# A change to a kernel

A Trainium2 kernel in Tile. Each change is traced through the code before it is run; then its result is given, and at the end why.

## The inputs

From the reference program:

~~~python
kernel_name = 'mk_flamingo_gated_d1_seqx_r4_439fe1'
~~~

The reference program's inputs, by name, type and shape:

~~~text
x: float32 [8, 256, 512]
ctx_2048: float32 [8, 256, 512]
g_xattn: float32 [1]
g_ffn: float32 [1]
L0_xattn_Wq: float32 [1024, 512]
L0_xattn_Wk: float32 [512, 128]
L0_xattn_Wv: float32 [512, 128]
L0_xattn_Wsk: float32 [512, 128]
L0_xattn_Wsv: float32 [512, 128]
L0_xattn_Wo: float32 [512, 512]
L0_ffn_w_router: float32 [512, 128]
L0_ffn_w_gate: float32 [512, 2048]
L0_ffn_w_up: float32 [512, 2048]
L0_ffn_w_down: float32 [256, 512]
L0_ffn_amplitudes: float32 [128, 8, 2]
L0_ffn_expert_scale: float32 [128]
L0_ffn_shared_w_gate: float32 [512, 512]
L0_ffn_shared_w_up: float32 [512, 512]
L0_ffn_shared_w_down: float32 [512, 512]
~~~

## The kernel

This version passes the check below. Parts that the changes do not touch are left out, as marked.

~~~python
from contextlib import ExitStack
from itertools import chain
import concourse.bass as bass
import concourse.tile as tile
from concourse import mybir
from concourse._compat import with_exitstack
from concourse.masks import make_identity
F32 = mybir.dt.float32
I32 = mybir.dt.int32
AF = mybir.ActivationFunctionType
ALU = mybir.AluOpType
AX = mybir.AxisListType
P = 128
B, T, HID = 8, 256, 512
NT = T // P
NC = HID // P
H, HK, D = 32, 8, 16
G = H // HK
NPAIR = HK // 2
Q = 32
NB = T // Q
NW = 3
WIN = 64
COLS = 2 * NW * Q
NK, I = 8, 256
E, TOPK = 128, 4
SI = 512
NSI = SI // P
LN_EPS, EPS = 1e-5, 1e-8
MASKED = 1e32
# ... lines 31 to 54 left out
):
    nc = tc.nc
    const = ctx.enter_context(tc.tile_pool(name="const", bufs=1))
    one = ctx.enter_context(tc.tile_pool(name="one", bufs=1))
    two = ctx.enter_context(tc.tile_pool(name="two", bufs=2))
    three = ctx.enter_context(tc.tile_pool(name="three", bufs=3))
    four = ctx.enter_context(tc.tile_pool(name="four", bufs=4))
    small = ctx.enter_context(tc.tile_pool(name="small", bufs=4))
    PS = bass.MemoryType.PSUM
    ps_sc = ctx.enter_context(tc.tile_pool(name="ps_sc", bufs=4, space=PS))
    ps_one = ctx.enter_context(tc.tile_pool(name="ps_one", bufs=1, space=PS))
    ps_gu = ctx.enter_context(tc.tile_pool(name="ps_gu", bufs=1, space=PS))
    sums = ctx.enter_context(
        tc.tile_pool(name="sums", bufs=1, space=bass.MemoryType.DRAM)
    )
    turns = [0]
    def next_bank(name):
        turns[0] += 1
        return ps_gu.tile([P, 2, T], F32, tag=f"gu{turns[0] % 3}", name=name)
    queue = []
    given = [-1.0]
    now = [0.0]
    GAP = 0.007
    def hold():
        me = object()
        queue.append(me)
        while queue[0] is not me or now[0] < given[0] + GAP:
            yield 0.4
    def give():
        queue.pop(0)
        given[0] = now[0]
    loaded = {}
    def load(b):
        xt = three.tile([P, NT, HID], F32, tag="x", name=f"x_{b}")
        nc.sync.dma_start(xt, x[b].rearrange("(t p) d -> p t d", p=P))
        return xt
    def load_context(b):
        ctT = one.tile([P, NC, T], F32, tag="sT" if b == 1 else "ctT", name=f"ctT_{b}")
        nc.sync.dma_start(ctT, context_t[b].rearrange("(c p) t -> p c t", p=P))
        return ctT
    def weight(src, rows, cols, name, eng):
        t = const.tile([P, rows // P, cols], F32, tag=name, name=name)
        eng.dma_start(t, src.rearrange("(c p) n -> p c n", p=P))
        return t
    loaded[0] = load(0), load_context(0)
    wsk_sb = weight(wsk, HID, HK * D, "wsk", nc.scalar)
    wk_sb = weight(wk, HID, HK * D, "wk", nc.scalar)
    wq_sb = const.tile([P, 2 * NC, HID], F32, tag="wq", name="wq")
    for half, eng in enumerate((nc.scalar, nc.sync)):
        eng.dma_start(
            wq_sb[:, half * NC : (half + 1) * NC, :],
            wq[half * HID : (half + 1) * HID].rearrange("(c p) n -> p c n", p=P),
        )
    wsv_sb = weight(wsv, HID, HK * D, "wsv", nc.scalar)
    wv_sb = weight(wv, HID, HK * D, "wv", nc.sync)
    loaded[1] = load(1), load_context(1)
    ident = const.tile([P, P], F32, tag="ident", name="ident")
    make_identity(nc, ident)
    neghalf = const.tile([P, NT], F32, tag="neghalf", name="neghalf")
    nc.gpsimd.memset(neghalf, -0.5)
    def norm(xt, tiles, name):
        n = len(tiles)
        stats = small.tile([P, NT, 6], F32, tag="stats", name=f"st_{name}")
        mv = small.tile([P, NT, 2], F32, tag="mv", name=f"mv_{name}")
        for j, t in enumerate(tiles):
            nc.vector.bn_stats(stats[:, j, :], xt[:, t, :])
            nc.vector.bn_aggr(mv[:, j, :], stats[:, j, :])
        veps = small.tile([P, NT], F32, tag="veps", name=f"ve_{name}")
        nc.vector.tensor_scalar(veps[:, :n], mv[:, :n, 1], LN_EPS, None, op0=ALU.add)
        rstd = small.tile([P, NT], F32, tag="rstd", name=f"rs_{name}")
        nc.gpsimd.tensor_tensor(rstd[:, :n], veps[:, :n], neghalf[:, :n], ALU.pow)
        def normed():
            xns = []
            for j, t in enumerate(tiles):
                xn = two.tile([P, HID], F32, tag="xn", name=f"xn_{name}_{t}")
                nc.vector.tensor_scalar(
                    xn, xt[:, t, :], mv[:, j, 0:1], rstd[:, j : j + 1],
                    op0=ALU.subtract, op1=ALU.mult,
                )
                xns.append(xn)
            return xns
        return normed
    def transposed(dst, src, t, name, bank):
        pt = bank([P, NC, P], f"tr_{name}_{t}")
        for c in range(NC):
            nc.tensor.transpose(pt[:, c, :], src[:, c * P : (c + 1) * P], ident)
        return lambda: nc.scalar.copy(dst[:, :, t * P : (t + 1) * P], pt)
    first_normed = norm(loaded[0][0], range(NT), "a0")()
    rows_i = const.tile([P, 1], I32, tag="rows_i", name="rows_i")
    nc.gpsimd.iota(rows_i, pattern=[[0, 1]], base=0, channel_multiplier=1)
    odd_i = const.tile([P, 1], I32, tag="odd_i", name="odd_i")
    nc.vector.tensor_scalar(
        odd_i, rows_i, D, D.bit_length() - 1, op0=ALU.bitwise_and, op1=ALU.logical_shift_right
    )
    kmask = const.tile([P, 2], F32, tag="kmask", name="kmask")
# ... lines 150 to 153 left out
    dist = three.tile([P, NPAIR, COLS], F32, tag="pr", name="dist")[:, 0, : NW * Q]
    slope = const.tile([P, 1], F32, tag="slope", name="slope")
# ... lines 156 to 170 left out
    nbias = const.tile([P, HK, NW * Q], F32, tag="nbias", name="nbias")
# ... lines 172 to 175 left out
    vpad = const.tile([P, NT * 2, (2 * HK + 1) * D], F32, tag="vpad", name="vpad")
    nc.gpsimd.memset(vpad.rearrange("p a n -> p (a n)"), 0.0)
    vbd = const.tile([P, P // Q, NT * 2, HK, 2 * D], F32, tag="vbd", name="vbd")
    gates = const.tile([P, 2], F32, tag="gates", name="gates")
    tg = const.tile([P, 2], F32, tag="tg", name="tg")
    wo_sb = const.tile([P, 2, 2, HID], F32, tag="wo", name="wo")
    mix = const.tile([E, NK], F32, tag="mix", name="mix")
    later = {}
    def other_weights():
        nc.sync.dma_start(gates[:, 0:1], g_xattn.partition_broadcast(P))
        nc.sync.dma_start(gates[:, 1:2], g_ffn.partition_broadcast(P))
        wo_v = wo.rearrange("(c kg r) n -> c r kg n", c=4, kg=4)
        for c in range(4):
            nc.sync.dma_start(
                wo_sb[c * 32 : (c + 1) * 32].rearrange("r kh gp n -> r (kh gp) n"), wo_v[c]
            )
        amp = const.tile([E, NK, 2], F32, tag="amp", name="amp")
        nc.sync.dma_start(amp, amplitudes)
        escale = const.tile([E, 1], F32, tag="escale", name="escale")
        nc.sync.dma_start(escale, expert_scale.rearrange("(e o) -> e o", o=1))
        later["wr"] = weight(w_router, HID, E, "wr", nc.sync)
        for i in range(2):
            for g in range(1, 5):
                load_gu(i, g)
        later["wd"] = weight(w_down, I, HID, "wd", nc.sync)
        later["sd"] = weight(sw_down[SI // 2 :], SI // 2, HID, "sd", nc.sync)
        return amp, escale
    def coefficients(amp, escale):
        nc.scalar.activation(tg, gates, AF.Tanh)
        psq = const.tile([E, NK, 2], F32, tag="psq", name="psq")
        nc.gpsimd.tensor_tensor(psq, amp, amp, ALU.mult)
        nc.gpsimd.tensor_tensor(mix, psq[:, :, 0], psq[:, :, 1], ALU.add)
        msum = const.tile([E, 1], F32, tag="msum", name="msum")
        nc.vector.tensor_reduce(msum, mix, AX.X, ALU.add)
        nc.vector.tensor_scalar(msum, msum, EPS, None, op0=ALU.add)
        mrec = const.tile([E, 1], F32, tag="mrec", name="mrec")
        nc.vector.reciprocal(mrec, msum)
        nc.vector.tensor_scalar(mix, mix, mrec, escale, op0=ALU.mult, op1=ALU.mult)
        nc.vector.tensor_scalar(mix, mix, 0.5, None, op0=ALU.mult)
    wgu = {}
    PIECES = NK + 2
    HALF = HID // 2
    scratch = {
        (k, g): sums.tile(
# ... lines 220 to 224 left out
    def load_gu(i, g):
        b, k = divmod(i, PIECES)
        if b >= B or (k >= NK and g > 2):
            return
        t = two.tile(
            [P, 1 if g == 3 else 2, 2, I], F32, tag=f"w{g}", name=f"w{g}_{i}"
        )
        wgu[i, g] = t
        if k >= NK:
            src = (sw_gate if g == 1 else sw_up)[:, (k - NK) * I : (k - NK + 1) * I]
            nc.sync.dma_start(
                t.rearrange("p a c n -> p (a c) n"), src.rearrange("(c p) n -> p c n", p=P)
            )
        elif b == 0:
            src = (w_gate, w_gate, w_up, w_up)[g - 1]
            rows = slice(HALF, HID) if g in (2, 4) else slice(0, HALF)
            nc.sync.dma_start(
                t[:, 0], src[rows, k * I : (k + 1) * I].rearrange("(c p) n -> p c n", p=P)
            )
        else:
            nc.sync.dma_start(t, scratch[k, g])
    def load_down(b, ic):
        wgu[b, "sd", ic] = t = two.tile([P, 1, 2, I], F32, tag="w3", name=f"sd_{b}_{ic}")
        nc.sync.dma_start(
            t.rearrange("p a c n -> p (a c n)"), sw_down[ic * P : (ic + 1) * P, :]
        )
    def after(i, g):
        b, k = divmod(i, PIECES)
        if g < 3:
            load_gu(i + 2, g)
        elif k < NK - 2:
            load_gu(i + 2, g)
        elif g == 3:
            load_down(b, k - (NK - 2))
        else:
            load_gu((b + 1) * PIECES + k - NK + 2, g)
    AFTER, BEFORE = 1.8, 0.8
    projected = {}
    def project(b):
        def own():
            if b > 1:
                yield from hold()
        def bank(shape, name):
            if b > 1:
                return ps_one.tile(shape, F32, tag="one", name=name)
            flat = next_bank(name).rearrange("p a n -> p (a n)")
            if len(shape) == 2:
                return flat[:, : shape[1]]
            if len(shape) == 3:
                return flat.rearrange("p (a n) -> p a n", a=shape[1])
            return flat.rearrange("p (a b n) -> p a b n", a=shape[1], b=shape[2])
        def free():
            if b > 1:
                give()
        if b > 1:
            while b > 2 and b - 3 not in stored:
                yield 0.5
            loaded[b] = load(b), load_context(b)
            yield 16.0
        xt, ctT = loaded[b]
        if b == 0:
            xns = first_normed
        else:
            normed = norm(xt, range(NT), f"a{b}")
            yield 3.0
            xns = normed()
            yield 3.0
        xnT = two.tile([P, NC, T], F32, tag="xo", name=f"xnT_{b}")
        for t in range(NT):
            yield from own()
            evict = transposed(xnT, xns[t], t, f"x{b}", bank)
            yield AFTER
            evict()
            free()
            yield BEFORE
        kT = two.tile([P, 2, 2, T], F32, tag="kT", name=f"kT_{b}")
        yield from own()
        pk = bank([P, 2, T], f"pk_{b}")
        for s, (w_sb, src) in enumerate(((wsk_sb, ctT), (wk_sb, xnT))):
# ... lines 304 to 309 left out
        for par in range(2):
# ... lines 311 to 316 left out
        qT = two.tile([P, NB, G, Q], F32, tag="qT", name=f"qT_{b}")
# ... lines 318 to 333 left out
        projected[b] = kT, qT
        yield from own()
        pv = bank([P, NT, 2, HK * D], f"pv_{b}")
        for t in range(NT):
            for s, (w_sb, src) in enumerate(((wsv_sb, ctT), (wv_sb, xnT))):
                for c in range(NC):
                    nc.tensor.matmul(
                        pv[:, t, s, :], lhsT=src[:, c, t * P : (t + 1) * P], rhs=w_sb[:, c, :],
                        start=(c == 0), stop=(c == NC - 1),
                    )
            yield AFTER
        nc.scalar.copy(
            vpad[:, :, D:].rearrange("p a (k r) -> p a k r", r=2 * D)[:, :, :, :D],
            pv.rearrange("p t s (k d) -> p (t s) k d", d=D),
        )
        free()
        yield BEFORE
    def attention(b):
        kT, qT = projected.pop(b)
        oT = two.tile([P, 2, 2, T], F32, tag="xo", name=f"oT_{b}")
        groups = [
# ... lines 355 to 359 left out
        def seen(row, qb):
            return row.rearrange("p (s k) -> p s k", s=2)[:, :, max(0, NW - 1 - qb) * Q :]
        def score(i):
            par, qb0 = groups[i]
            scs = [
                ps_sc.tile([P, 2 * COLS + P], F32, tag="sc", name=f"sc_{b}_{i}_{p}")
# ... lines 366 to 379 left out
        def soften(i, j, p, scs, pr, nmax, den):
            par, qb0 = groups[i]
            part = seen(pr[:, p, :], qb0 + j)
            n = part.shape[2]
            bias = nbias[:, 2 * p + par, NW * Q - n :]
            nc.vector.tensor_tensor_reduce(
                out=part, in0=seen(scs[p][:, j * COLS : (j + 1) * COLS], qb0 + j),
                in1=bass.AP(
                    tensor=bias.tensor, offset=bias.offset,
                    ap=[list(bias.ap[0]), [0, 2], [1, n]],
                ),
                scale=1.0, scalar=3.0e38, op0=ALU.add, op1=ALU.min,
                accum_out=nmax[:, p : p + 1],
            )
            exps.append((part, nmax[:, p : p + 1], den[:, p : p + 1]))
        def exponentials():
            for part, nmax, den in exps:
                nc.scalar.activation(
                    part, part, AF.Exp, bias=nmax, scale=-1.0, accum_out=den
                )
            exps.clear()
        exps = []
        def divide(i, j, pr, den):
            rden = small.tile([P, NPAIR], F32, tag="rden", name=f"rd_{b}_{i}_{j}")
            nc.vector.reciprocal(rden, den)
            for p in range(NPAIR):
                part = seen(pr[:, p, :], groups[i][1] + j)
                nc.gpsimd.tensor_scalar(
                    part, part, rden[:, p : p + 1], 1.0, op0=ALU.mult, op1=ALU.mult
                )
        def turn(u, pr, pt):
            qb = groups[u // 2][1] + u % 2
            lo = max(0, NW - 1 - qb) * Q
            nc.vector.transpose(
                pt[:, u % 4].rearrange("p c (s k) -> p (c s) k", s=2)[:, :, lo:],
                pr.rearrange("p c (s k) -> p (c s) k", s=2)[:, :, lo:],
            )
# ... lines 417 to 442 left out
        def take(m, scs):
            par, qb0 = groups[2 * m]
            for gp in range(2):
                nc.scalar.copy(
                    oT[:, gp, par, qb0 * Q : qb0 * Q + P], scs[gp][:, 2 * COLS :]
                )
        n = len(groups)
        prs, dens, pts = {}, {}, {}
        for u in range(2 * n + 4):
            i, j = divmod(u, 2)
            if u == 1:
                for qd in range(P // Q):
                    for g in range(G):
                        at = D * (1 - g % 2)
                        nc.sync.dma_start(
                            vbd[g * Q : (g + 1) * Q, qd].rearrange("p a k r -> p a (k r)"),
                            vpad[qd * Q : (qd + 1) * Q, :, at : at + 2 * HK * D],
                        )
            m = i // 2 - 1 if i >= 3 and i % 2 else None
            if j == 0:
                if i < n:
                    scs = score(i)
                elif m is not None:
                    scs = [
                        ps_sc.tile([P, 2 * COLS + P], F32, tag="sc", name=f"sc_{b}_{i}_{p}")
# ... lines 468 to 472 left out
            if i < n:
                prs[u] = three.tile([P, NPAIR, COLS], F32, tag="pr", name=f"pr_{b}_{u}")
                nmax = small.tile([P, NPAIR], F32, tag="nmax", name=f"nm_{b}_{u}")
                dens[u] = small.tile([P, NPAIR], F32, tag="den", name=f"dn_{b}_{u}")
            yield 1.0
            for step, ps in enumerate(((0,), (1,), (2, 3))):
# ... lines 479 to 482 left out
                if step == 0 and 0 <= u - 1 < 2 * n:
                    divide((u - 1) // 2, (u - 1) % 2, prs[u - 1], dens.pop(u - 1))
                if step == 1 and 0 <= u - 2 < 2 * n:
                    k = (u - 2) // 4
                    if (u - 2) % 4 == 0:
                        pts[k] = two.tile(
# ... lines 489 to 491 left out
                if step == 1 and j == 1 and m is not None:
                    take(m, scs)
                    if m == n // 4 - 1:
                        start(tail(b, 0, oT), 0.30, total=37.0)
                if u < 2 * n + 2:
                    yield 1.0 if i < n else 0.8
        start(tail(b, 1, oT), 0.31 if b > 0 else 0.26, total=37.0)
        yield 0.1
    hTs, coef, turned = {}, {}, set()
    sides = {}
    def token_sums(b, hT):
        sT = one.tile([P, NC, T], F32, tag="sT", name=f"sT_{b}").rearrange(
            "p s (c n) -> p s c n", n=P
        )
        a11, a12 = hT[:, : NC // 2, :P], hT[:, NC // 2 :, :P]
        a21, a22 = hT[:, : NC // 2, P:], hT[:, NC // 2 :, P:]
        nc.vector.tensor_add(sT[:, 0], a21, a22)
        nc.vector.tensor_sub(sT[:, 1], sT[:, 0], a11)
        nc.vector.tensor_sub(sT[:, 2], a11, a21)
        nc.vector.tensor_sub(sT[:, 3], a12, sT[:, 1])
        return sT
    def tail(b, t, oT):
        def bank(shape, name):
            return ps_one.tile(shape, F32, tag="one", name=name)
        n = f"{b}_{t}"
        xt, _ = loaded[b]
# ... lines 518 to 521 left out
        po = bank([P, HID], f"po_{n}")
# ... lines 523 to 533 left out
        normed = norm(xt, [t], f"f{b}")
# ... lines 535 to 537 left out
        if t == 0:
            hTs[b] = two.tile([P, NC, T], F32, tag="hT", name=f"hT_{b}")
        hT = hTs[b]
        yield from hold()
        evict = transposed(hT, xn, t, f"f{b}", bank)
        yield 2.5
        evict()
        give()
        yield 2.5
        turned.add((b, t))
        if t == NT - 1 and b > 0:
            sides[b] = token_sums(b, hT)
        yield from hold()
        pl = bank([P, E], f"pl_{n}")
        for c in range(NC):
            nc.tensor.matmul(
                pl, lhsT=hT[:, c, t * P : (t + 1) * P], rhs=later["wr"][:, c, :],
                start=(c == 0), stop=(c == NC - 1),
            )
        yield 3.5
        nmax = small.tile([P, 1], F32, tag="rnm", name=f"rnm_{n}")
        nc.vector.tensor_reduce(nmax, pl, AX.X, ALU.max, negate=True)
        prob = one.tile([P, E + 4], F32, tag="prob", name=f"prob_{n}")
        nc.gpsimd.memset(prob[:, E:], -1.0)
        den = small.tile([P, 1], F32, tag="rdn", name=f"rdn_{n}")
# ... lines 563 to 565 left out
        rden = small.tile([P, 1], F32, tag="rrd", name=f"rrd_{n}")
        nc.vector.reciprocal(rden, den)
        nc.vector.tensor_scalar(prob[:, :E], prob[:, :E], rden, None, op0=ALU.mult)
        top = small.tile([P, 8], F32, tag="top", name=f"top_{n}")
        nc.vector.max(out=top, in_=prob[:, :E])
        tsum = small.tile([P, 1], F32, tag="tsum", name=f"tsum_{n}")
        nc.vector.tensor_reduce(tsum, top[:, :TOPK], AX.X, ALU.add)
        nc.vector.memset(top[:, TOPK:], -1.0)
        rest = one.tile([P, E + 4], F32, tag="rest", name=f"rest_{n}")
# ... lines 575 to 578 left out
        rts = small.tile([P, 1], F32, tag="rts", name=f"rts_{n}")
# ... lines 580 to 585 left out
        selT = one.tile([P, P], F32, tag="selT", name=f"selT_{n}")
# ... lines 587 to 593 left out
        cf = small.tile([P, NK], F32, tag="cf", name=f"cf_{n}")
        nc.vector.tensor_scalar(cf, pc, rts, None, op0=ALU.mult)
        give()
        coef[b, t] = cf
        yield 0.0
    stored = set()
    def tanh(gate, name):
        th = four.tile([P, I], F32, tag="th", name=name)
        nc.scalar.activation(th, gate, AF.Tanh, scale=0.5)
        return th
    def silu2(th, gate):
        nc.vector.scalar_tensor_tensor(
            out=th, in0=th, scalar=1.0, in1=gate, op0=ALU.add, op1=ALU.mult
        )
    def feed_forward(b):
        while b > 0 and b - 1 not in stored:
            yield 0.2
        while (b, 0) not in turned or b > 0 and b not in sides:
            yield 0.2
        hT = hTs[b]
        xt, _ = loaded[b]
        mixed = [one.tile([P, I], F32, tag=f"mixed{t}", name=f"mixed_{b}_{t}") for t in range(NT)]
        ths, ups, todo = {}, {}, []
        def mix_in(k, t):
            th = ths.pop((k, t))
            cf = coef[b, t][:, k : k + 1]
            if k == 0:
                nc.vector.tensor_scalar(mixed[t], th, cf, None, op0=ALU.mult)
            else:
                nc.vector.scalar_tensor_tensor(
                    out=mixed[t], in0=th, scalar=cf, in1=mixed[t], op0=ALU.mult, op1=ALU.add
                )
        def plain(k, t):
            i = b * PIECES + k
            w = [wgu[i, g] for g in range(1, 5)]
            pg = next_bank(f"gu_{b}_{t}_{k}")
            for j, (lower, upper) in enumerate(((w[0], w[1]), (w[2], w[3]))):
                for c in range(NC):
                    nc.tensor.matmul(
                        pg[:, j, :], lhsT=hT[:, c, t * P : (t + 1) * P],
                        rhs=(lower if c < NC // 2 else upper)[:, 0, c % (NC // 2), :],
                        start=(c == 0), stop=(c == NC - 1),
                    )
            def act():
                th = tanh(pg[:, 0, :], f"th_{b}_{t}_{k}")
                yield 0.7
                silu2(th, pg[:, 0, :])
                nc.vector.tensor_mul(th, th, pg[:, 1, :])
                ths[k, t] = th
            todo.append(act())
        def weight_sums(k):
            w = [wgu[k, g] for g in range(1, 5)]
            nc.gpsimd.tensor_sub(w[0][:, 1], w[2][:, 0], w[0][:, 0])
            nc.gpsimd.tensor_sub(w[1][:, 1], w[3][:, 0], w[0][:, 1])
            nc.gpsimd.tensor_sub(w[3][:, 1], w[1][:, 0], w[1][:, 1])
            for g in (1, 2, 4):
                nc.sync.dma_start(scratch[k, g], w[g - 1])
        def last_sum(k):
            w = [wgu[k, g] for g in range(1, 5)]
            nc.gpsimd.tensor_sub(w[2][:, 0], w[3][:, 0], w[2][:, 0])
            nc.sync.dma_start(scratch[k, 3], w[2])
        if b == 0:
            order = [(0, 0), (1, 0), (0, 1), (1, 1)]
            order += [(k, t) for k in range(2, NK) for t in range(NT)]
            for k, t in order:
                while (b, t) not in turned:
                    yield 0.2
                plain(k, t)
                cost = 3.46
                if len(todo) > 1:
                    for step in todo.pop(0):
                        yield step
                        cost -= step
                while len(ths) > 3:
                    mix_in(*next(iter(ths)))
                if t == 0:
                    weight_sums(k)
                yield cost
                if t == 1:
                    last_sum(k)
                    for g in range(1, 5):
                        after(k, g)
            for step in todo.pop():
                yield step
        else:
            sT = sides.pop(b)
            lower, upper = range(NC // 2), range(NC // 2, NC)
            sides_of = {
                1: [hT[:, c, :P] for c in lower],
                2: [hT[:, c, :P] for c in upper],
                3: [sT[:, 3, c, :] for c in lower],
                4: [hT[:, c, P:] for c in upper],
                5: [sT[:, 0, c, :] for c in lower],
                6: [sT[:, 1, c, :] for c in lower],
                7: [sT[:, 2, c, :] for c in lower],
            }
            weights_of = {1: (1, 0), 5: (1, 1), 2: (2, 0), 6: (2, 1), 7: (3, 0), 3: (4, 0), 4: (4, 1)}
        def block(k, m, dst, first=False):
            g, j = weights_of[m]
            w = wgu[b * PIECES + k, g]
            for c in range(NC // 2):
                nc.tensor.matmul(
                    dst, lhsT=sides_of[m][c], rhs=w[:, j, c, :],
                    start=(first and c == 0), stop=(c == NC // 2 - 1), skip_group_check=True,
                )
        odd, even, tiles = {}, {}, {}
        def tmp(pool, tag, k):
            t = tiles[tag, k] = pool.tile([P, I], F32, tag=tag, name=f"{tag}_{b}_{k}")
            return t
        def one_and_five(k):
            odd[k] = next_bank(f"m15_{b}_{k}")
            block(k, 1, odd[k][:, 0, :], first=True)
            block(k, 5, odd[k][:, 1, :])
            after(b * PIECES + k, 1)
        def keep_one_and_five(k):
            nc.scalar.copy(tmp(two, "u", k), odd[k][:, 0, :])
            nc.scalar.copy(tmp(two, "m5", k), odd[k][:, 1, :])
        def seven_and_six(k):
            even[k] = next_bank(f"m76_{b}_{k}")
            block(k, 7, even[k][:, 0, :], first=True)
            block(k, 6, even[k][:, 1, :])
            after(b * PIECES + k, 3)
        def keep_seven(k):
            u, m7 = tiles["u", k], tmp(two, "m7", k)
            nc.scalar.copy(m7, even[k][:, 0, :])
            yield 0.6
            nc.vector.tensor_add(u, u, even[k][:, 1, :])
            nc.gpsimd.tensor_add(m7, m7, u)
            nc.gpsimd.tensor_add(m7, m7, tiles.pop(("m5", k)))
        def two_and_three(k):
            block(k, 2, odd[k][:, 0, :])
            block(k, 3, odd[k][:, 1, :])
            after(b * PIECES + k, 2)
        def first_tile(k):
            bank = odd.pop(k)
            nc.vector.tensor_add(tmp(one, "up0", k), tiles["u", k], bank[:, 1, :])
            th = tanh(bank[:, 0, :], f"th_{b}_0_{k}")
            yield 0.6
            silu2(th, bank[:, 0, :])
            ths[k, 0] = th
        def four(k):
            block(k, 4, even[k][:, 0, :])
            after(b * PIECES + k, 4)
        def second_gate(k):
            gate = tmp(one, "gate1", k)
            nc.vector.tensor_add(gate, tiles.pop(("u", k)), even.pop(k)[:, 0, :])
            yield 0.5
            th = tanh(gate, f"th_{b}_1_{k}")
            yield 0.6
            silu2(th, gate)
            ths[k, 1] = th
        def mix_product(k, t):
            th, up = ths.pop((k, t)), tiles.pop(("m7" if t else "up0", k))
            nc.vector.scalar_tensor_tensor(
                out=th if k else mixed[t], in0=th, scalar=coef[b, t][:, k : k + 1], in1=up,
                op0=ALU.mult, op1=ALU.mult,
            )
            if k:
                nc.gpsimd.tensor_add(mixed[t], mixed[t], th)
        if b > 0:
            for k in range(NK):
                one_and_five(k)
                if k:
                    yield from first_tile(k - 1)
                yield 1.13 if k else 1.73
                if k:
                    four(k - 1)
                keep_one_and_five(k)
                if k:
                    mix_product(k - 1, 0)
                    yield 0.86
                seven_and_six(k)
                if k:
                    yield from second_gate(k - 1)
                yield 0.63 if k else 1.73
                two_and_three(k)
                if k:
                    mix_product(k - 1, 1)
                yield from keep_seven(k)
                yield 1.13
        i = b * PIECES + NK
        shT = one.tile([P, NSI, T], F32, tag="shT", name=f"shT_{b}")
        def act(ic, pg):
            th = tanh(pg[:, 0, :], f"sth_{b}_{ic}")
            yield 0.7
            silu2(th, pg[:, 0, :])
            nc.vector.scalar_tensor_tensor(
                out=shT[:, ic, :], in0=th, scalar=0.5, in1=pg[:, 1, :],
                op0=ALU.mult, op1=ALU.mult,
            )
        last = None
        for ic in range(NSI):
            pg = next_bank(f"ps_{b}_{ic}")
            for j in range(2):
                w = wgu[i + ic // 2, j + 1].rearrange("p a c n -> p (a c) n")
                for c in range(NC):
                    nc.tensor.matmul(
                        pg[:, j, :], lhsT=w[:, c, ic % 2 * P : (ic % 2 + 1) * P],
                        rhs=hT[:, c, :], start=(c == 0), stop=(c == NC - 1),
                    )
                if ic == 0 and b > 0:
                    if j == 0:
                        yield from first_tile(NK - 1)
                        yield 1.13
                        four(NK - 1)
                        mix_product(NK - 1, 0)
                        yield 0.86
                    else:
                        yield from second_gate(NK - 1)
                        yield 0.63
            if ic % 2:
                for g in range(1, 3):
                    after(i + ic // 2, g)
            cost = 3.46 if ic > 0 or b == 0 else 0.0
            if last is not None:
                yield from act(*last)
                cost -= 0.7
            last = ic, pg
            if ic == 1 and b > 0:
                mix_product(NK - 1, 1)
            for kt in list(ths) if b == 0 else ():
                mix_in(*kt)
            yield cost
            if ic == 2:
                pm = next_bank(f"pm_{b}").rearrange("p t (j n) -> p t j n", j=2)
                for t in range(NT):
                    for j in range(2):
                        nc.tensor.transpose(
                            pm[:, t, j, :], mixed[t][:, j * P : (j + 1) * P], ident
                        )
        mT = one.tile([P, NT, 2, P], F32, tag="mT", name=f"mT_{b}")
        nc.scalar.copy(mT, pm)
        late = act(*last)
        for t in range(NT):
            po = next_bank(f"pd_{b}_{t}").rearrange("p a n -> p (a n)")
            down = [wgu[b, "sd", ic].rearrange("p a c n -> p (a c n)") for ic in range(NSI // 2)]
            down += [later["sd"][:, ic, :] for ic in range(NSI // 2)]
            inner = [(shT[:, ic, t * P : (t + 1) * P], down[ic]) for ic in range(NSI)]
            inner[2:2] = [(mT[:, t, j, :], later["wd"][:, j, :]) for j in range(2)]
            cost = 5.2
            for j, (lhsT, rhs) in enumerate(inner):
                if t == 0 and j == NSI:
                    for step in late:
                        yield step
                        cost -= step
                nc.tensor.matmul(
                    po, lhsT=lhsT, rhs=rhs, start=(j == 0), stop=(j == len(inner) - 1)
                )
            if t == NT - 1:
                for k in range(2):
                    load_gu((b + 1) * PIECES + k, 3)
            yield cost
            nc.vector.scalar_tensor_tensor(
                out=xt[:, t, :], in0=po, scalar=tg[:, 1:2], in1=xt[:, t, :],
                op0=ALU.mult, op1=ALU.add,
            )
            nc.sync.dma_start(out[b, t * P : (t + 1) * P, :], xt[:, t, :])
        stored.add(b)
    EARLY, FIRST = -0.2, -0.15
    active = []
    def start(gen, length, at=None, total=8.0):
        active.append([now[0] if at is None else at, gen, length / total])
    def run(until):
        while active:
            item = min(active, key=lambda a: a[0])
            if item[0] >= until:
                return
            now[0] = item[0]
            cost = next(item[1], None)
            if cost is None:
                active.remove(item)
            else:
                item[0] += cost * item[2]
    with tc.manual_schedule():
        chunks = chain(project(0), project(1))
        while 0 not in projected:
            next(chunks)
        coef_in = other_weights()
        for k, _ in enumerate(attention(0)):
            now[0] = FIRST - 0.01 * (72 - k)
            slot, at = divmod(k, 4)
            if at == 0 or (at == 2 and slot < 9):
                next(chunks, None)
            if k == 24:
                coefficients(*coef_in)
            if at % 2 == 0 and active:
                next(active[0][1], None)
        for _ in chunks:
            pass
        now[0] = FIRST
        for b in range(B):
            if b + 1 < B:
                at = b + (EARLY if b > 0 else FIRST)
                run(at)
                start(attention(b + 1), 0.86, at=at, total=74.1)
            run(float(b) if b > 0 else -0.1)
            start(feed_forward(b), b + 1.0 - now[0], total=73.2 if b > 0 else 80.6)
            if b + 2 < B:
                start(project(b + 2), 0.62, at=b + 0.01, total=60.0)
        run(float(B + 1))
_INS = [
    "x", "ctx_2048", "g_xattn", "g_ffn",
# ... lines 896 to 900 left out
def kernel(**inputs):
# ... lines 902 to 906 left out
    for name in _INS:
# ... lines 908 to 914 left out
        args.append(
            nc.dram_tensor(f"in_{name}", a.shape, mybir.dt.from_np(a.dtype), kind="ExternalInput").ap()
        )
    args.append(nc.dram_tensor("out_0", (B, T, HID), F32, kind="ExternalOutput").ap())
# ... lines 919 to 923 left out
~~~

## The check

Each version is built for the chip and then run in the instruction-level simulator with its race detector on. The run must end, and the outputs must be finite and agree with the reference within bounds. A version can fail by a data race, a semaphore race, a deadlock, NaN or inf, wrong values, a read of memory that it has not written, or a refusal by the build. The simulator fills memory that was never written with NaN and refuses most reads of bytes that still belong to an earlier tile. Tile gives a tile its slot at its first write; tiles of one tag take their slots in the order in which the code first writes them, while other ready work may be reordered; a deadlock over slots is found when the kernel is built.

## Change 1, to the kernel above

~~~diff
--- before.py
+++ after.py
@@ -96,11 +96,16 @@
         t = const.tile([P, rows // P, cols], F32, tag=name, name=name)
         eng.dma_start(t, src.rearrange("(c p) n -> p c n", p=P))
         return t
-    loaded[0] = load(0), load_context(0)
+    x_0 = three.tile([P, NT, HID], F32, tag="x", name="x_0")
+    ctT_0 = load_context(0)
     wsk_sb = weight(wsk, HID, HK * D, "wsk", nc.scalar)
-    wk_sb = weight(wk, HID, HK * D, "wk", nc.scalar)
+    for t in range(NT):
+        nc.sync.dma_start(x_0[:, t, :], x[0, t * P : (t + 1) * P, :])
+    loaded[0] = x_0, ctT_0
     wq_sb = const.tile([P, 2 * NC, HID], F32, tag="wq", name="wq")
     for half, eng in enumerate((nc.scalar, nc.sync)):
+        if half:
+            wk_sb = weight(wk, HID, HK * D, "wk", nc.scalar)
         eng.dma_start(
             wq_sb[:, half * NC : (half + 1) * NC, :],
             wq[half * HID : (half + 1) * HID].rearrange("(c p) n -> p c n", p=P),
@@ -139,7 +144,7 @@
         for c in range(NC):
             nc.tensor.transpose(pt[:, c, :], src[:, c * P : (c + 1) * P], ident)
         return lambda: nc.scalar.copy(dst[:, :, t * P : (t + 1) * P], pt)
-    first_normed = norm(loaded[0][0], range(NT), "a0")()
+    first_normed = [norm(loaded[0][0], [t], f"a0_{t}")()[0] for t in range(NT)]
     rows_i = const.tile([P, 1], I32, tag="rows_i", name="rows_i")
     nc.gpsimd.iota(rows_i, pattern=[[0, 1]], base=0, channel_multiplier=1)
     odd_i = const.tile([P, 1], I32, tag="odd_i", name="odd_i")
@@ -194,12 +199,13 @@
         escale = const.tile([E, 1], F32, tag="escale", name="escale")
         nc.sync.dma_start(escale, expert_scale.rearrange("(e o) -> e o", o=1))
         later["wr"] = weight(w_router, HID, E, "wr", nc.sync)
+        return amp, escale
+    def feed_forward_weights():
         for i in range(2):
             for g in range(1, 5):
                 load_gu(i, g)
         later["wd"] = weight(w_down, I, HID, "wd", nc.sync)
         later["sd"] = weight(sw_down[SI // 2 :], SI // 2, HID, "sd", nc.sync)
-        return amp, escale
     def coefficients(amp, escale):
         nc.scalar.activation(tg, gates, AF.Tanh)
         psq = const.tile([E, NK, 2], F32, tag="psq", name="psq")
@@ -260,6 +266,81 @@
             load_gu((b + 1) * PIECES + k - NK + 2, g)
     AFTER, BEFORE = 1.8, 0.8
     projected = {}
+    def project_first():
+        xt, ctT = loaded[0]
+        xnT = two.tile([P, NC, T], F32, tag="xo", name="xnT_0")
+        kT = two.tile([P, 2, 2, T], F32, tag="kT", name="kT_0")
+        qT = two.tile([P, NB, G, Q], F32, tag="qT", name="qT_0")
+        tiles = [slice(t * P, (t + 1) * P) for t in range(NT)]
+        def bank(name, shape):
+            flat = ps_sc.tile([P, 512], F32, tag="sc", name=name)
+            return flat.rearrange("p (a n) -> p a n", a=shape) if shape else flat
+        def keys(s, cols):
+            w_sb, src = ((wsk_sb, ctT), (wk_sb, xnT))[s]
+            for c in range(NC):
+                nc.tensor.matmul(
+                    pk[:, s, cols], lhsT=w_sb[:, c, :], rhs=src[:, c, cols],
+                    start=(c == 0), stop=(c == NC - 1),
+                )
+        def put_keys(s, cols):
+            for par in range(2):
+                nc.scalar.activation(
+                    kT[:, par, s, cols], pk[:, s, cols], AF.Copy, scale=kmask[:, par : par + 1]
+                )
+        def queries(pq, g, cols, cs):
+            for c in cs:
+                nc.tensor.matmul(
+                    pq, lhsT=wq_sb[:, c, g * P : (g + 1) * P],
+                    rhs=(ctT if c < NC else xnT)[:, c % NC, cols],
+                    start=(c == 0), stop=(c == 2 * NC - 1),
+                )
+        def put_queries(pq, g, t):
+            blocks = slice(t * NB // NT, (t + 1) * NB // NT)
+            nc.scalar.activation(
+                qT[:, blocks, g, :], pq.rearrange("p (b q) -> p b q", q=Q), AF.Copy, scale=-0.25
+            )
+        pk = bank("pk_0", 2)
+        keys(0, slice(0, T))
+        pqs = [next_bank(f"pq_0_{g}")[:, 0, :P] for g in range(G - 1)]
+        pqs.append(ps_one.tile([P, P], F32, tag="one", name="pq_0_3"))
+        for g in range(G):
+            queries(pqs[g], g, tiles[0], range(NC))
+        put_keys(0, slice(0, T))
+        transposed(xnT, first_normed[0], 0, "x0", lambda shape, name: bank(name, NC))()
+        keys(1, tiles[0])
+        for g in range(G):
+            queries(pqs[g], g, tiles[0], range(NC, 2 * NC))
+        put_keys(1, tiles[0])
+        for g in range(G):
+            put_queries(pqs[g], g, 0)
+        projected[0] = kT, qT
+        yield
+        evict = transposed(xnT, first_normed[1], 1, "x0", lambda shape, name: bank(name, NC))
+        yield
+        evict()
+        keys(1, tiles[1])
+        yield
+        put_keys(1, tiles[1])
+        pv = next_bank("pv_0").rearrange("p t (s n) -> p t s n", s=2)
+        for t in range(NT):
+            for s, (w_sb, src) in enumerate(((wsv_sb, ctT), (wv_sb, xnT))):
+                for c in range(NC):
+                    nc.tensor.matmul(
+                        pv[:, t, s, :], lhsT=src[:, c, tiles[t]], rhs=w_sb[:, c, :],
+                        start=(c == 0), stop=(c == NC - 1),
+                    )
+            yield
+        put_values(pv)
+        for g in range(G):
+            pq = next_bank(f"pq_0_{g}_1")[:, 0, :P]
+            queries(pq, g, tiles[1], range(2 * NC))
+            yield
+            put_queries(pq, g, 1)
+    def put_values(pv):
+        nc.scalar.copy(
+            vpad[:, :, D:].rearrange("p a (k r) -> p a k r", r=2 * D)[:, :, :, :D],
+            pv.rearrange("p t s (k d) -> p (t s) k d", d=D),
+        )
     def project(b):
         def own():
             if b > 1:
@@ -282,13 +363,10 @@
             loaded[b] = load(b), load_context(b)
             yield 16.0
         xt, ctT = loaded[b]
-        if b == 0:
-            xns = first_normed
-        else:
-            normed = norm(xt, range(NT), f"a{b}")
-            yield 3.0
-            xns = normed()
-            yield 3.0
+        normed = norm(xt, range(NT), f"a{b}")
+        yield 3.0
+        xns = normed()
+        yield 3.0
         xnT = two.tile([P, NC, T], F32, tag="xo", name=f"xnT_{b}")
         for t in range(NT):
             yield from own()
@@ -342,10 +420,7 @@
                         start=(c == 0), stop=(c == NC - 1),
                     )
             yield AFTER
-        nc.scalar.copy(
-            vpad[:, :, D:].rearrange("p a (k r) -> p a k r", r=2 * D)[:, :, :, :D],
-            pv.rearrange("p t s (k d) -> p (t s) k d", d=D),
-        )
+        put_values(pv)
         free()
         yield BEFORE
     def attention(b):
@@ -450,7 +525,7 @@
         prs, dens, pts = {}, {}, {}
         for u in range(2 * n + 4):
             i, j = divmod(u, 2)
-            if u == 1:
+            if u == (1 if b > 0 else 2):
                 for qd in range(P // Q):
                     for g in range(G):
                         at = D * (1 - g % 2)
@@ -480,9 +555,9 @@
                 for p in ps:
                     if i < n:
                         soften(i, j, p, scs, prs[u], nmax, dens[u])
-                if step == 0 and 0 <= u - 1 < 2 * n:
+                if step == (0 if b > 0 else 1) and 0 <= u - 1 < 2 * n:
                     divide((u - 1) // 2, (u - 1) % 2, prs[u - 1], dens.pop(u - 1))
-                if step == 1 and 0 <= u - 2 < 2 * n:
+                if step == (1 if b > 0 else 2) and 0 <= u - 2 < 2 * n:
                     k = (u - 2) // 4
                     if (u - 2) % 4 == 0:
                         pts[k] = two.tile(
@@ -495,7 +570,7 @@
                         start(tail(b, 0, oT), 0.30, total=37.0)
                 if u < 2 * n + 2:
                     yield 1.0 if i < n else 0.8
-        start(tail(b, 1, oT), 0.31 if b > 0 else 0.26, total=37.0)
+        start(tail(b, 1, oT), 0.31 if b > 0 else 0.18, total=37.0)
         yield 0.1
     hTs, coef, turned = {}, {}, set()
     sides = {}
@@ -545,7 +620,7 @@
         give()
         yield 2.5
         turned.add((b, t))
-        if t == NT - 1 and b > 0:
+        if t == NT - 1:
             sides[b] = token_sums(b, hT)
         yield from hold()
         pl = bank([P, E], f"pl_{n}")
@@ -608,86 +683,36 @@
     def feed_forward(b):
         while b > 0 and b - 1 not in stored:
             yield 0.2
-        while (b, 0) not in turned or b > 0 and b not in sides:
+        while b not in sides:
             yield 0.2
         hT = hTs[b]
         xt, _ = loaded[b]
         mixed = [one.tile([P, I], F32, tag=f"mixed{t}", name=f"mixed_{b}_{t}") for t in range(NT)]
-        ths, ups, todo = {}, {}, []
-        def mix_in(k, t):
-            th = ths.pop((k, t))
-            cf = coef[b, t][:, k : k + 1]
-            if k == 0:
-                nc.vector.tensor_scalar(mixed[t], th, cf, None, op0=ALU.mult)
+        ths = {}
+        def sub(k, which):
+            w = [wgu[k, g] for g in range(1, 5)]
+            if which == 1:
+                nc.vector.tensor_sub(w[0][:, 1], w[2][:, 0], w[0][:, 0])
+            elif which == 3:
+                nc.vector.tensor_sub(w[2][:, 0], w[3][:, 0], w[2][:, 0])
             else:
-                nc.vector.scalar_tensor_tensor(
-                    out=mixed[t], in0=th, scalar=cf, in1=mixed[t], op0=ALU.mult, op1=ALU.add
-                )
-        def plain(k, t):
-            i = b * PIECES + k
-            w = [wgu[i, g] for g in range(1, 5)]
-            pg = next_bank(f"gu_{b}_{t}_{k}")
-            for j, (lower, upper) in enumerate(((w[0], w[1]), (w[2], w[3]))):
-                for c in range(NC):
-                    nc.tensor.matmul(
-                        pg[:, j, :], lhsT=hT[:, c, t * P : (t + 1) * P],
-                        rhs=(lower if c < NC // 2 else upper)[:, 0, c % (NC // 2), :],
-                        start=(c == 0), stop=(c == NC - 1),
-                    )
-            def act():
-                th = tanh(pg[:, 0, :], f"th_{b}_{t}_{k}")
-                yield 0.7
-                silu2(th, pg[:, 0, :])
-                nc.vector.tensor_mul(th, th, pg[:, 1, :])
-                ths[k, t] = th
-            todo.append(act())
-        def weight_sums(k):
-            w = [wgu[k, g] for g in range(1, 5)]
-            nc.gpsimd.tensor_sub(w[0][:, 1], w[2][:, 0], w[0][:, 0])
-            nc.gpsimd.tensor_sub(w[1][:, 1], w[3][:, 0], w[0][:, 1])
-            nc.gpsimd.tensor_sub(w[3][:, 1], w[1][:, 0], w[1][:, 1])
-            for g in (1, 2, 4):
-                nc.sync.dma_start(scratch[k, g], w[g - 1])
-        def last_sum(k):
-            w = [wgu[k, g] for g in range(1, 5)]
-            nc.gpsimd.tensor_sub(w[2][:, 0], w[3][:, 0], w[2][:, 0])
-            nc.sync.dma_start(scratch[k, 3], w[2])
-        if b == 0:
-            order = [(0, 0), (1, 0), (0, 1), (1, 1)]
-            order += [(k, t) for k in range(2, NK) for t in range(NT)]
-            for k, t in order:
-                while (b, t) not in turned:
-                    yield 0.2
-                plain(k, t)
-                cost = 3.46
-                if len(todo) > 1:
-                    for step in todo.pop(0):
-                        yield step
-                        cost -= step
-                while len(ths) > 3:
-                    mix_in(*next(iter(ths)))
-                if t == 0:
-                    weight_sums(k)
-                yield cost
-                if t == 1:
-                    last_sum(k)
-                    for g in range(1, 5):
-                        after(k, g)
-            for step in todo.pop():
-                yield step
-        else:
-            sT = sides.pop(b)
-            lower, upper = range(NC // 2), range(NC // 2, NC)
-            sides_of = {
-                1: [hT[:, c, :P] for c in lower],
-                2: [hT[:, c, :P] for c in upper],
-                3: [sT[:, 3, c, :] for c in lower],
-                4: [hT[:, c, P:] for c in upper],
-                5: [sT[:, 0, c, :] for c in lower],
-                6: [sT[:, 1, c, :] for c in lower],
-                7: [sT[:, 2, c, :] for c in lower],
-            }
-            weights_of = {1: (1, 0), 5: (1, 1), 2: (2, 0), 6: (2, 1), 7: (3, 0), 3: (4, 0), 4: (4, 1)}
+                nc.gpsimd.tensor_sub(w[1][:, 1], w[3][:, 0], w[0][:, 1])
+                nc.gpsimd.tensor_sub(w[3][:, 1], w[1][:, 0], w[1][:, 1])
+        def keep(k, *groups):
+            for g in groups:
+                nc.sync.dma_start(scratch[k, g], wgu[k, g])
+        sT = sides.pop(b)
+        lower, upper = range(NC // 2), range(NC // 2, NC)
+        sides_of = {
+            1: [hT[:, c, :P] for c in lower],
+            2: [hT[:, c, :P] for c in upper],
+            3: [sT[:, 3, c, :] for c in lower],
+            4: [hT[:, c, P:] for c in upper],
+            5: [sT[:, 0, c, :] for c in lower],
+            6: [sT[:, 1, c, :] for c in lower],
+            7: [sT[:, 2, c, :] for c in lower],
+        }
+        weights_of = {1: (1, 0), 5: (1, 1), 2: (2, 0), 6: (2, 1), 7: (3, 0), 3: (4, 0), 4: (4, 1)}
         def block(k, m, dst, first=False):
             g, j = weights_of[m]
             w = wgu[b * PIECES + k, g]
@@ -750,27 +775,45 @@
             )
             if k:
                 nc.gpsimd.tensor_add(mixed[t], mixed[t], th)
-        if b > 0:
-            for k in range(NK):
-                one_and_five(k)
-                if k:
-                    yield from first_tile(k - 1)
-                yield 1.13 if k else 1.73
-                if k:
-                    four(k - 1)
-                keep_one_and_five(k)
-                if k:
-                    mix_product(k - 1, 0)
-                    yield 0.86
-                seven_and_six(k)
-                if k:
-                    yield from second_gate(k - 1)
-                yield 0.63 if k else 1.73
-                two_and_three(k)
-                if k:
-                    mix_product(k - 1, 1)
-                yield from keep_seven(k)
-                yield 1.13
+        first = b == 0
+        if first:
+            for which in (1, 3, 2):
+                sub(0, which)
+            keep(0, 1)
+        for k in range(NK):
+            more = first and k + 1 < NK
+            one_and_five(k)
+            if first:
+                keep(k, 3)
+            if k:
+                yield from first_tile(k - 1)
+            yield 1.13 if k else 1.73
+            if k:
+                four(k - 1)
+            keep_one_and_five(k)
+            if k:
+                mix_product(k - 1, 0)
+                yield 0.86
+            if first:
+                keep(k, 2)
+            seven_and_six(k)
+            if k:
+                yield from second_gate(k - 1)
+            if more:
+                sub(k + 1, 1)
+            yield 0.63 if k else 1.73
+            if first:
+                keep(k, 4)
+            two_and_three(k)
+            if k:
+                mix_product(k - 1, 1)
+            yield from keep_seven(k)
+            if more:
+                sub(k + 1, 3)
+                sub(k + 1, 2)
+            yield 1.13
+            if more:
+                keep(k + 1, 1)
         i = b * PIECES + NK
         shT = one.tile([P, NSI, T], F32, tag="shT", name=f"shT_{b}")
         def act(ic, pg):
@@ -791,7 +834,7 @@
                         pg[:, j, :], lhsT=w[:, c, ic % 2 * P : (ic % 2 + 1) * P],
                         rhs=hT[:, c, :], start=(c == 0), stop=(c == NC - 1),
                     )
-                if ic == 0 and b > 0:
+                if ic == 0:
                     if j == 0:
                         yield from first_tile(NK - 1)
                         yield 1.13
@@ -804,15 +847,13 @@
             if ic % 2:
                 for g in range(1, 3):
                     after(i + ic // 2, g)
-            cost = 3.46 if ic > 0 or b == 0 else 0.0
+            cost = 3.46 if ic > 0 else 0.0
             if last is not None:
                 yield from act(*last)
                 cost -= 0.7
             last = ic, pg
-            if ic == 1 and b > 0:
+            if ic == 1:
                 mix_product(NK - 1, 1)
-            for kt in list(ths) if b == 0 else ():
-                mix_in(*kt)
             yield cost
             if ic == 2:
                 pm = next_bank(f"pm_{b}").rearrange("p t (j n) -> p t j n", j=2)
@@ -824,25 +865,32 @@
         mT = one.tile([P, NT, 2, P], F32, tag="mT", name=f"mT_{b}")
         nc.scalar.copy(mT, pm)
         late = act(*last)
+        down = [wgu[b, "sd", ic].rearrange("p a c n -> p (a c n)") for ic in range(NSI // 2)]
+        down += [later["sd"][:, ic, :] for ic in range(NSI // 2)]
+        pds = []
         for t in range(NT):
             po = next_bank(f"pd_{b}_{t}").rearrange("p a n -> p (a n)")
-            down = [wgu[b, "sd", ic].rearrange("p a c n -> p (a c n)") for ic in range(NSI // 2)]
-            down += [later["sd"][:, ic, :] for ic in range(NSI // 2)]
-            inner = [(shT[:, ic, t * P : (t + 1) * P], down[ic]) for ic in range(NSI)]
-            inner[2:2] = [(mT[:, t, j, :], later["wd"][:, j, :]) for j in range(2)]
-            cost = 5.2
+            pds.append(po)
+            for ic in range(NSI // 2):
+                nc.tensor.matmul(
+                    po, lhsT=shT[:, ic, t * P : (t + 1) * P], rhs=down[ic],
+                    start=(ic == 0), stop=False,
+                )
+        for k in range(2):
+            load_gu((b + 1) * PIECES + k, 3)
+        cost = 3.46
+        for step in late:
+            yield step
+            cost -= step
+        yield cost
+        for t, po in enumerate(pds):
+            inner = [(mT[:, t, j, :], later["wd"][:, j, :]) for j in range(2)]
+            inner += [
+                (shT[:, ic, t * P : (t + 1) * P], down[ic]) for ic in range(NSI // 2, NSI)
+            ]
             for j, (lhsT, rhs) in enumerate(inner):
-                if t == 0 and j == NSI:
-                    for step in late:
-                        yield step
-                        cost -= step
-                nc.tensor.matmul(
-                    po, lhsT=lhsT, rhs=rhs, start=(j == 0), stop=(j == len(inner) - 1)
-                )
-            if t == NT - 1:
-                for k in range(2):
-                    load_gu((b + 1) * PIECES + k, 3)
-            yield cost
+                nc.tensor.matmul(po, lhsT=lhsT, rhs=rhs, start=False, stop=(j == len(inner) - 1))
+            yield 3.46
             nc.vector.scalar_tensor_tensor(
                 out=xt[:, t, :], in0=po, scalar=tg[:, 1:2], in1=xt[:, t, :],
                 op0=ALU.mult, op1=ALU.add,
@@ -865,15 +913,16 @@
             else:
                 item[0] += cost * item[2]
     with tc.manual_schedule():
-        chunks = chain(project(0), project(1))
-        while 0 not in projected:
-            next(chunks)
+        chunks = chain(project_first(), project(1))
+        next(chunks)
         coef_in = other_weights()
         for k, _ in enumerate(attention(0)):
             now[0] = FIRST - 0.01 * (72 - k)
             slot, at = divmod(k, 4)
-            if at == 0 or (at == 2 and slot < 9):
+            if at in (0, 2) if slot < 3 else at in (1, 3):
                 next(chunks, None)
+            if k == 16:
+                feed_forward_weights()
             if k == 24:
                 coefficients(*coef_in)
             if at % 2 == 0 and active:
@@ -886,8 +935,13 @@
                 at = b + (EARLY if b > 0 else FIRST)
                 run(at)
                 start(attention(b + 1), 0.86, at=at, total=74.1)
-            run(float(b) if b > 0 else -0.1)
-            start(feed_forward(b), b + 1.0 - now[0], total=73.2 if b > 0 else 80.6)
+            at = float(b) if b > 0 else FIRST
+            run(at)
+            while b == 0 and b not in sides:
+                at += 0.01
+                run(at)
+            now[0] = at
+            start(feed_forward(b), b + 1.0 - now[0], total=73.2)
             if b + 2 < B:
                 start(project(b + 2), 0.62, at=b + 0.01, total=60.0)
         run(float(B + 1))
~~~

### Trace

1. Hunks in order.
- Loads: `x_0` takes a slot of tag "x" and is filled by two DMAs. `wk_sb` is issued between the two halves of `wq`.
- Norm: `first_normed` now makes one norm per tile.
- Weights: `other_weights` is split, and `feed_forward_weights` is called at k == 16.
- New `project_first`: `xnT`, `kT`, `qT`; "sc" tiles of `ps_sc`; three `ps_gu` banks; one `ps_one` bank. `put_values` is factored out.
- `project`: its b == 0 branch is removed.
- Attention, for b = 0: the vbd DMAs move from u 1 to 2, and divide and turn move by one step. The tail pace changes.
- `token_sums` now also runs for b = 0. Feed-forward uses the seven-product form everywhere, with new `sub` and `keep`.
- Down projection: two banks are open together.
- Driver: chunk cadence and the start of the first feed-forward.

2. Loads and norm. `x_0` is written in full by rows t = 0 and 1 before `norm` reads it. `wk_sb` is bound when half = 1, before `keys(1, ...)`. With n = 1, `rstd[:, :1]` and `neghalf[:, :1]` match. Two `xn` tiles fit `two`. Closed.

3. What does `project_first` hold when it first yields? "sc" has bufs=4, and [P, 512] F32 is one 2 KiB bank per slot.
- `pk = bank("pk_0", 2)` is first written by `keys(0, slice(0, T))`: one slot.
- `tr_x0` for t = 0 takes a second slot and is finished by its immediate `scalar.copy`.
- `keys(1, tiles[0])` and `put_keys(1, tiles[0])` use pk, but pk's last accessors, `keys(1, tiles[1])` and `put_keys(1, tiles[1])`, come after two further yields. pk therefore stays live across the first yield.

The three `next_bank` tiles and the "one" tile end at `put_queries(..., 0)`, before that yield.

4. Which "sc" tile is written next? The driver does `next(chunks)` once, then enters `attention(0)`. At u = 0, i = 0, j = 0 it runs `scs = score(i)` before `yield 1.0`. The body of `score` is partly left out. The printed part makes a list of "sc" tiles indexed by p, and `soften` reads `scs[p]` for `ps` in `((0,), (1,), (2, 3))`. So the list has at least entries 0 to 3: four tiles S0 to S3, a full "sc" pool. That all four are written inside `score` is the natural reading, since it hands the list back to `soften`.

5. Slots by hand. The order of first writes is pk, tr0, S0, S1, S2, S3, then tr1. tr1 is the `transposed(xnT, first_normed[1], 1, ...)` run at k = 0, after attention's first yield.
- pk holds one slot. tr0's slot returns after its copy.
- S0, S1 and S2 take the other three.
- S3 needs a fifth live tile's worth of space: either pk or one of S0 to S2 must end.

6. Can pk end before S3? Its end needs `put_keys(1, tiles[1])`, hence `keys(1, tiles[1])`, which reads the second half of `xnT`. `evict()` writes that half from tr1. tr1 is of the same tag and is first written after S3. So S3 waits for pk, pk for tr1, and tr1 for its turn behind S3. This is a cycle.

7. Can S0 end before S3 instead? S0 is read by `soften(0, 0, 0, ...)` at u = 0 and by `soften(0, 1, 0, ...)` at u = 1, through `scs[p][:, j * COLS : (j + 1) * COLS]`. On VectorE, `soften(0, 0, 3, ...)` lies between them and needs S3. The Trainium skill's PSUM page states that the VectorE queue is strict FIFO. In code order the u = 1 read sits behind one that waits for S3, and the same holds for S1 and S2. Only a scheduler that lifts u = 1's soften above u = 0's p = 3 could escape, and the driver is inside `tc.manual_schedule()`, which suggests that the written order is kept. The removed b == 0 path took its banks from `next_bank`, not "sc", so it had no such overlap. This is a finding: a deadlock over slots.

8. Next place: does the vbd DMA at u == 2 see the values? Printed yields per u are one plus three, so u = 0 gives k 0 to 3, u = 1 gives k 4 to 7, and u = 2 begins before item k = 8. Chunk steps:
- k = 0: tr1
- k = 2: evict and keys
- k = 4: `put_keys` and pv t = 0
- k = 6: pv t = 1
- k = 8: `put_values(pv)`

The DMAs from vpad are issued when the generator moves from k = 7 to k = 8, before the body of k = 8. In program order they read vpad with only `nc.gpsimd.memset(vpad..., 0.0)` behind them, and the copy of the values becomes a later write that waits for them. Batch 0 would get zero values in `vbd`. A yield in the left-out line 479 could shift the count, but the driver's `divmod(k, 4)` fits four per u. This is a second finding, of wrong values, met only if the build finishes.

9. `sT` for b = 0: tag "sT" is shared with `ctT_1`. `for _ in chunks: pass` ends project(1) before `tail(0, 1)` reaches `token_sums`. Closed by that line.

10. Weight sums. `sub(0, 1)` reads w[2] before `sub(0, 3)` overwrites it, and `sub(0, 2)` does not read w[2]. `keep(k, 3)` and `keep(k, 2)` precede `seven_and_six`, and `keep(k, 4)` precedes `two_and_three`. Each `after` reload is written after the keep that reads the old tile, including k = 7. GpSimd touches SBUF only. Closed.

11. Down projection. In bank turns ic = 2 is a, pm is b, ic = 3 is c, pd0 is a and pd1 is b. pm is copied to `mT` first, and a's act ran at ic = 3. `late` reads c. Each open group has its own bank, so `start=(ic == 0)` clears no other group. Clean.

12. The first feed-forward waits on `while b == 0 and b not in sides`, which tail(0, 1) ends. Closed.

13. Weighing. The slot cycle of steps 5 to 7 would be found at build and stands first. The vbd order of step 8 would be met next, as wrong values. The doubt lies in the left-out body of `score` and in how far `manual_schedule` fixes order; if the cycle is avoided, F is the likely result. A refusal over slots is expected.

Verdict before the run: it deadlocks (chance of passing: 4 in 100).

### Result

The version deadlocked.

~~~text
DeadlockException: Deadlock detected!
Tile sc_0_0_3_300 (needed by I-304, InstMatmult from kernel.py::448) is waiting for a slot of tag 'sc' of pool 'ps_sc' (bufs=4); all of that tag's slots are held by pk_0_225, sc_0_0_0_297, sc_0_0_1_298, sc_0_0_2_299.
If the tiles on a line above must be live at the same time, raise bufs= for their tag or give some of them another tag.
  line 973, in kernel: with tile.TileContext(nc) as tc:
~~~

## Trying a fix

Steps 5 to 7 found it: S3 is sc_0_0_3_300, its matmul I-304 waits, and pk_0_225 plus sc_0_0_0_297, sc_0_0_1_298 and sc_0_0_2_299 hold the 4 slots. Late keys and tr1 need banks outside "sc". Step 8's vbd order is mended too.

~~~diff
--- before.py
+++ after.py
@@ -316,7 +316,11 @@
         projected[0] = kT, qT
         yield
-        evict = transposed(xnT, first_normed[1], 1, "x0", lambda shape, name: bank(name, NC))
+        def late_bank(shape, name):
+            flat = next_bank(name).rearrange("p a n -> p (a n)")
+            return flat.rearrange("p (a n) -> p a n", a=NC)
+        evict = transposed(xnT, first_normed[1], 1, "x0", late_bank)
         yield
         evict()
+        pk = next_bank("pk_0_1")
         keys(1, tiles[1])
         yield
@@ -526,5 +530,5 @@
         for u in range(2 * n + 4):
             i, j = divmod(u, 2)
-            if u == (1 if b > 0 else 2):
+            if u == (1 if b > 0 else 3):
                 for qd in range(P // Q):
                     for g in range(G):
~~~

The first pk now ends before the first yield, and the second transpose and keys use free `ps_gu` banks, so all four score tiles find slots. At u == 3 the vbd DMAs follow `put_values` at k = 8, and the value products likely start no earlier than u = 6. The extra bank turns only shift the rotation of three. The remaining risks are hidden lines and the new timing of `coef` and `sides` for batch 0, which the build had not proved. Chance of passing: 77 in 100.

The patched version passed the check.

The run confirms that the slot deadlock is gone; the patched version was not run on a chip. The patch cures the fault. It gives up one u of lead for batch 0's vbd DMAs. Calling the chunks earlier in the driver might keep that lead. "Late keys and tr1 need banks" is proven for neither alone, and the u == 3 hunk was not tested alone either. The start of the value products was guessed from left-out lines.

## Why change 1 failed

The deciding rule is from the stated check: tiles of one tag are first written in the code's order, and each takes its slot at that write. The message gives the holders; the reason none ends first is read from the code. Before the change, the b == 0 path took its banks from `next_bank`, so "sc" was free for the scores.

On a chip. The build stops while the instructions are being ordered, so no program exists and nothing reaches a chip.

The trace in hindsight. Steps 5 to 7 decided it.

Step 3 is false in "come after two further yields": `keys(1, tiles[1])` follows one further yield, and only `put_keys(1, tiles[1])` follows two. The conclusion stands.

Step 4 rested on the left-out body of `score`; the message settles that four tiles are needed. Step 7 guessed what `manual_schedule` fixes; the result settles that no escape was found.

Step 8's second fault was never run by itself, and is likely: `put_values(pv)` comes at k = 8, after the `vbd` DMAs issued on entry to u = 2. The patched version lacks it: its DMAs for batch 0 are issued on entry to u = 3, after the body of k = 11.

To carry over. When a prologue generator borrows a tile from a pool that the next stage fills completely, check at each yield which borrowed tiles still have accessors ahead, and whether those accessors need a later tile of the same tag or stand in the kept order behind a write that waits for a slot.
